# A change to a kernel

A Trainium2 kernel in raw Bass. Each change is traced through the code before it is run; then its result is given, and at the end why.

## The inputs

From the reference program:

~~~python
kernel_name = 'mk_prb_d2_jaxref_r8_0fd839'
~~~

The reference program's inputs, by name, type and shape:

~~~text
L0_attn_x: float32 [8, 512, 128]
L0_attn_W_qkv: float32 [128, 384]
L0_attn_W_proj: float32 [128, 128]
L0_attn_b_proj: float32 [128]
L0_attn_lambda_q1: float32 [4]
L0_attn_lambda_k1: float32 [4]
L0_attn_lambda_q2: float32 [4]
L0_attn_lambda_k2: float32 [4]
L0_attn_subln_w: float32 [8]
L0_ffn_weight: float32 [128, 128]
L0_ffn_bias: float32 [128]
L1_attn_w_qkv: float32 [128, 384]
L1_attn_w_proj: float32 [128, 128]
L1_ffn_k0: bool [256, 512]
L1_ffn_k1: bool [512, 512]
L1_ffn_k2: bool [512, 128]
L1_ffn_s0: float32 []
L1_ffn_s1: float32 []
L1_ffn_s2: float32 []
~~~

## The kernel

This version passes the check below. Parts that the changes do not touch are left out, as marked.

~~~python
from contextlib import ExitStack
import numpy as np
import concourse.bass as bass
from concourse import mybir
ALU = mybir.AluOpType
ACT = mybir.ActivationFunctionType
AX = mybir.AxisListType
F32 = mybir.dt.float32
F32R = mybir.dt.float32r
BF16 = mybir.dt.bfloat16
I32 = mybir.dt.int32
U8 = mybir.dt.uint8
P = 128
NSEQ, N, D = 8, 512, 128
T = N // P
H, HD = 16, 8
STEPS = 16
PARTS = 2
DQK = (4, 8)
ROWS = tuple(PARTS * PARTS * d for d in DQK)
TILES = (4, 2)
TILE_ROWS = (32, 64)
HEADS = (2 * H, H)
SCALE = (4 ** -0.5, 8 ** -0.5)
BOUND = (60.0, 84.0)
NORM_LIMIT = tuple(b * b * (1 - 2.0 ** -6) for b in BOUND)
VW = HD + 1
VHEAD = 2 * VW
VROW = (H - 1) * VHEAD + 32 + 2
FF = 512
NF = FF // P
BLOCK = 32
FP6_MAX = 7.5
SCALE_EPS = 1e-30
EPS = 1e-5
FLT_MAX = float(np.finfo(np.float32).max)
SQUARE_CLAMP = 2e19
LAMBDA_INIT = 0.8 - 0.6 * float(np.exp(-0.3 * 12))
RSQRT_SEED = float(0x5F3759DF)
NEWTON = 3
RSQRT_OPS = 2 + 3 * NEWTON
RSQRT_HALF = 2 + 3
WARM = 60
ORDER = ([("A", 0), ("B", 0), ("A", 1), ("B", 1), ("C", 0)] + [(kind, b - (kind == "C")) for b in range(2, 6) for kind in "ABC"]
         + [("A", 6), ("B", 6), ("A", 7), ("B", 7), ("C", 5), ("C", 6), ("C", 7)])
UNITS = len(ORDER)
INDEX = {unit: u for u, unit in enumerate(ORDER)}
TAKER = dict(x_t0="dve", x_t1="dve", q0="dve", k0="dve", v0="dve", q1="dve", k1="dve", v1="dve",
             qk_norm0="dve", qk_norm1="dve", w_t="dve", quant_t="dve", quant_mm="dve", regroup="dve", out_t0="act", out_t1="act",
             project0="dve", project1="dve", ff0="act", ff1="act", ff1_b="act", ff2="act", ff2_b="act", ff_t="dve")
PE_ONLY = ("ff1", "ff2")
PROLOGUE = [*(("norm0", 0, part) for part in range(5)), ("x_t0", 0), ("q0", 0), ("k0", 0), ("v0", 0), ("qk_norm0", 0), ("exact0", 0)]
OWN_BANK = {("q0", 0): 4, ("k0", 0): 5, ("v0", 0): None}
FIRST = [
    {0: [("setup", 0)], 4: [("quant_w", 0)], 6: [("quant", 0, 0), ("quant", 0, 1)],
     7: [("w_t", 0), ("quant", 0, 2), ("quant", 0, 3)], 8: [("quant", 0, 4)], 9: [("take", 0, "A", 0), ("quant", 0, 5)],
     10: [("quant", 0, 6), ("regroup", 0, "A", 0)], 11: [("quant_t", 0), ("norm0", 1, 0), ("norm0", 1, 1)],
     12: [("bias", 0), ("quant_mm", 0)], 14: [("norm0", 1, 2), ("norm0", 1, 3)]},
    {0: [("norm0", 1, 4), ("x_t0", 1), ("q0", 1)], 1: [("take", 0, "A", 1), ("k0", 1)], 2: [("regroup", 0, "A", 1), ("qk_norm0", 1)],
     3: [("quant", 1, 0)], 4: [("v0", 1), ("quant", 1, 1), ("quant", 1, 2)], 6: [("quant", 1, 3)], 7: [("quant", 1, 4)],
     8: [("quant", 1, 5)], 9: [("exact0", 1), ("take", 0, "B", 0), ("quant", 1, 6)], 10: [("regroup", 0, "B", 0)],
     11: [("quant_t", 1)], 12: [("bias", 1)], 13: [("quant_mm", 1)]},
    {1: [("take", 0, "B", 1), ("regroup", 0, "B", 1), ("combine", 0, 0)],
     3: [("combine", 0, 1), ("combine", 0, 2), ("combine", 0, 3)], 5: [("combine", 0, 4), ("combine", 0, 5)], 6: [("out_t0", 0)],
     7: [("project0", 0), ("norm1", 0, 0)], 8: [("norm1", 0, 1)], 9: [("take", 1, "A", 0), ("norm1", 0, 2), ("norm1", 0, 3)],
     10: [("regroup", 1, "A", 0)], 11: [("norm1", 0, 4)], 12: [("x_t1", 0)], 13: [("q1", 0)],
     14: [("rope", 0, "q", 0), ("rope", 0, "q", 1), ("ff0", 0, 0)], 15: [("k1", 0)]},
    {0: [("take", 1, "A", 1), ("rope", 0, "k", 0)], 1: [("v1", 0)], 2: [("rope", 0, "k", 1), ("regroup", 1, "A", 1)],
     3: [("qk_norm1", 0), ("norm0", 2, 0)], 5: [("exact1", 0), ("ff0", 0, 1), ("norm0", 2, 1)], 6: [("ff0", 0, 2), ("ff0", 0, 3)],
     7: [("norm0", 2, 2), ("norm0", 2, 3)], 8: [("norm0", 2, 4), ("x_t0", 2)], 9: [("take", 1, "B", 0), ("q0", 2)],
     10: [("regroup", 1, "B", 0)], 11: [("k0", 2)], 12: [("ff1", 0, 0)],
     13: [("quant", 2, 0), ("quant", 2, 1), ("quant", 2, 2), ("quant", 2, 3), ("ff1_b", 0, 0)], 14: [("ff1", 0, 1), ("quant", 2, 4)],
     15: [("ff1_b", 0, 1), ("quant", 2, 5), ("quant", 2, 6)]},
    {1: [("ff1", 0, 2), ("take", 1, "B", 1), ("ff1_b", 0, 2)], 2: [("regroup", 1, "B", 1)],
     3: [("quant_t", 2), ("bias", 2), ("combine", 1, 0), ("combine", 1, 1), ("combine", 1, 2)], 4: [("quant_mm", 2)],
# ... lines 76 to 80 left out
LOOP = [
# ... lines 82 to 96 left out
LAST = [
# ... lines 98 to 128 left out
EPILOGUE = [("take", 7, "C", 1), ("regroup", 7, "C", 1), ("out_t1", 7), ("project1", 7)]
def of_body(table, b):
    return {s: [(name, b + off, *args) for name, off, *args in items] for s, items in table.items()}
TABLE = [*FIRST, *(of_body(table, b) for b in range(2, 6) for table in LOOP), *LAST]
def is_job(item):
    return item[0] in TAKER and item[0] not in PE_ONLY
def taker(item):
    return "act" if item == ("v0", 0) else TAKER[item[0]]
class Plan:
    def __init__(self):
        self.made, self.taken, self.before = {}, {}, {}
# ... lines 140 to 150 left out
PLAN = Plan()
class Unit:
    def __init__(self, u):
        self.u = u
        self.kind, self.b = ORDER[u]
        self.layer = 1 if self.kind == "C" else 0
        self.first_step = STEPS * u
        self.v = (0 if self.b in (0, 7) else 1) if self.layer == 0 else 1 if self.b in (5, 7) else 0
        self.stack = "D" if (self.kind, self.b) == ("C", 6) else self.kind
        self.times = 0 if self.stack == "D" else self.b - (self.stack == "C" and self.b == 7)
    def pairs(self, s):
        return [(2 * (self.first_step + s) + half) % 3 for half in range(2)]
    def slot(self, s):
        return (self.first_step + s) % 3
def values_free(layer, b):
    U = Unit(INDEX["C" if layer else "A", b])
    earlier = [u for u in range(U.u) if Unit(u).v == U.v]
    return STEPS * (earlier[-1] + 1) if earlier else 0
def rows(ap, n):
    return ap.unsqueeze(len(ap.shape)).broadcast_to(list(ap.shape) + [n])
def two_layers(nc, x_in, w_qkv0, w_proj0, b_proj0, lq1, lk1, lq2, lk2, subln, w_ffn0, b_ffn0,
               w_qkv1, w_proj1, k0, k1, k2, s0, s1, s2, rope, out):
    with ExitStack() as ctx:
        def sb(name, shape, dt):
            return ctx.enter_context(nc.sbuf_tensor(name, shape, dt))
        def sem(name):
            return ctx.enter_context(nc.semaphore(name))
        ps_s = ctx.enter_context(nc.psum_tensor("ps_s", [P, 6, N], F32))
        ps_pv = ctx.enter_context(nc.psum_tensor("ps_pv", [P, N], F32))
        ps_misc = ctx.enter_context(nc.psum_tensor("ps_misc", [P, N], F32))
# ... lines 181 to 189 left out
        xn = sb("xn", [P, T, D], F32)
# ... lines 191 to 194 left out
        quant = sb("quant", [P, N], F32)
        quant_t = sb("quant_t", [P, N], F32)
# ... lines 197 to 207 left out
        w1_v = sb("w1_v", [P, D], F32)
        raw = heads[:].rearrange("p a t d -> p (a t d)")
        w0_raw, w1_raw, wf_raw = raw[:, 0:2 * D], raw[:, 2 * D:4 * D], raw[:, 4 * D:5 * D]
        w0_qk = sb("w0_qk", [P, 2, D], F32)
        w1_qk = sb("w1_qk", [P, 2, D], F32)
        wp0 = sb("wp0", [P, D], F32)
        wp1 = sb("wp1", [P, D], F32)
        wf_t = sb("wf_t", [P, D], F32)
        k0_u8 = pv_sb[:, 0:2 * FF // 4].bitcast(U8).rearrange("p (a f) -> p a f", a=2)
        k1_u8 = quant_t[:].bitcast(U8).rearrange("p (a f) -> p a f", a=NF)
        k2_u8 = pv_sb[:, 2 * FF // 4:2 * FF // 4 + NF * D // 4].bitcast(U8).rearrange("p (a f) -> p a f", a=NF)
# ... lines 219 to 221 left out
        trig = sb("trig", [P, 2, N], F32)
        bias = sb("bias", [P, 2, D], F32)
        lam_in = sb("lam_in", [P, 4, 4], F32)
        small = sb("small", [P, 24], F32)
        sub_col = sb("sub_col", [P, 1], F32)
        s_bc = sb("s_bc", [P, 3], F32)
# ... lines 228 to 238 left out
        parts_dram = nc.dram_tensor("parts_dram", [16, 2, 4, P, N], F32, kind="Internal").ap()
        x_loaded = sem("x_loaded")
        waits_passed = sem("waits_passed")
        w0_loaded = sem("w0_loaded")
        w_loaded = sem("w_loaded")
# ... lines 244 to 246 left out
        setup_ops = sem("setup_ops")
# ... lines 248 to 261 left out
        quant_ops = sem("quant_ops")
# ... lines 263 to 280 left out
        LN_OPS = 7 + RSQRT_OPS
        SPLIT_OPS = 2
        ROPE_OPS = 3
        QUANT_OPS = 13
        QUANT_AT = (0, 3, 4, 6, 8, 10, 12, 13)
        COMBINE_OPS = 7 + RSQRT_OPS
        SHIFT_OPS = 2
        BOUND_OPS = 8
        GEN_USES = tuple(n * T + 1 for n in HEADS)
        W_DMAS = 19
        SETUP_FOR_PE, SETUP_OPS = 5, 23
        K_ONES = 16 * 6
        WRITTEN = (16 * 2, 16 * 3)
        LOADED = (16 * 2 * TILES[0], 16 * 2 * TILES[1])
        HALF_LOADED = 16 * 3 * TILES[1]
        SHIFTED, HALF_SHIFTED = 16 * PARTS, 16 * PARTS * TILES[1]
        TAKEN = dict(dve=job_taken, act=job_taken_act)
        def wait(eng, s, value):
            if value > 0:
                eng.wait_ge(s, value)
        def wait_taken(eng, item):
            e, n = PLAN.taken[item]
            eng.wait_ge(TAKEN[e], n)
        def own_instruction(eng):
            eng.sem_inc(waits_passed, 1)
        def operands(U):
            if U.stack == "C":
                return q_c, k_c, 0, 8
            return q_ab, k_ab, (4 if U.stack == "B" else 0), (8 if U.stack == "D" else 4)
        def flag_of(layer, b):
            p = b + 8 * layer
            return flags[0:1, p:p + 1]
        def bank_of(item):
            if item in OWN_BANK:
                return ps_pv[:] if OWN_BANK[item] is None else ps_s[:, OWN_BANK[item], :]
            return ps_misc[:]
        def write_q(eng, layer, b):
            eng.wait_ge(split_ops[layer], (2 * b + 1) * SPLIT_OPS)
            own_instruction(eng)
            for a in (0, 2):
                eng.dma_start(parts_of(layer, b, 0)[:, a:a + 2], qk_parts[:, 0].bitcast(F32)).then_inc(parts_written[layer][0], 16)
        def write_k(eng, layer, b):
            eng.wait_ge(split_ops[layer], (2 * b + 2) * SPLIT_OPS)
            own_instruction(eng)
            eng.dma_start(parts_of(layer, b, 1)[:, 0:2], qk_parts[:, 1].bitcast(F32)).then_inc(parts_written[layer][1], 16)
            eng.dma_start(parts_of(layer, b, 1)[:, 2:3], qk_parts[:, 1, 1:2].bitcast(F32)).then_inc(parts_written[layer][1], 16)
            eng.dma_start(parts_of(layer, b, 1)[:, 3:4], qk_parts[:, 1, 0:1].bitcast(F32)).then_inc(parts_written[layer][1], 16)
        def parts_of(layer, b, i):
            return parts_dram[b + 8 * layer, i].rearrange("a p n -> p a n")
        def group(U, half):
            return U.stack if half is None else "DE"[half]
        def load(eng, U, i, half=None):
            layer, d = U.layer, DQK[U.layer]
            dst = operands(U)[i]
            slot, n = operands(U)[2:]
            eng.wait_ge(parts_written[layer][i], WRITTEN[i] * (U.b + 1))
            own_instruction(eng)
            src = parts_dram[U.b + 8 * layer, i]
            if layer == 0:
                src = src.rearrange("a (d s g l) n -> s g (a d) l n", d=d, s=2, g=TILES[0])[0 if U.kind == "A" else 1]
            else:
                src = src.rearrange("a (d g l) n -> g (a d) l n", d=d, g=TILES[1])
            first, n = (0, n) if half is None else (n // 2 * half, n // 2)
            for g in range(TILES[layer]):
                r = TILE_ROWS[layer] * g
                eng.dma_start(dst[r:r + ROWS[layer], slot + first:slot + first + n].bitcast(F32),
                              src[g, :, first:first + n]).then_inc(qk_loaded[group(U, half)], 16)
        def load_shift(eng, U, half=None):
            layer = U.layer
            q = operands(U)[0]
            slot, n = operands(U)[2:]
            eng.wait_ge(shift_ops[layer], SHIFT_OPS * (U.b + 1))
            own_instruction(eng)
            h0 = H if U.kind == "B" else 0
            for i in range(PARTS):
                if half is None:
                    eng.dma_start(q[ROWS[layer] + i::TILE_ROWS[layer], slot:slot + n].bitcast(F32),
                                  shift[h0:h0 + H, i, :].bitcast(F32)).then_inc(shift_loaded[U.stack], 16)
                    continue
                for g in range(TILES[layer]):
                    r, h = TILE_ROWS[layer] * g + ROWS[layer] + i, n * g + n // 2 * half
                    eng.dma_start(q[r:r + 1, n // 2 * half:n // 2 * (half + 1)].bitcast(F32),
                                  shift[h:h + n // 2, i, :].bitcast(F32)).then_inc(shift_loaded[group(U, half)], 16)
        def unit(kind, b):
            return Unit(INDEX[kind, b])
        def own_values(place):
            return v_aug[:, place, :, 0:H * VHEAD].rearrange("p t (h e) -> p t h e", h=H)[:, :, :, VW:VW + HD]
        block = ctx.enter_context(nc.Block())
        @block.sync
        def _(sp):
            x_dram = x_in.rearrange("b (p t) d -> b p (t d)", t=T)
            sp.dma_start(x_all[:, 0], x_dram[0].rearrange("p (t d) -> p t d", t=T)).then_inc(x_loaded, 16)
            sp.dma_start(w0_raw, w_qkv0[:, 0:2 * D]).then_inc(w0_loaded, 16)
            sp.dma_start(w0_v[:], w_qkv0[:, 2 * D:3 * D]).then_inc(w0_loaded, 16)
            sp.dma_start(w1_raw, w_qkv1[:, 0:2 * D]).then_inc(w_loaded, 16)
            sp.dma_start(w1_v[:], w_qkv1[:, 2 * D:3 * D]).then_inc(w_loaded, 16)
            sp.dma_start(wf_raw, w_ffn0).then_inc(w_loaded, 16)
            sp.dma_start(bias[:, 0, :], b_proj0.partition_broadcast(P)).then_inc(w_loaded, 16)
            sp.dma_start(bias[:, 1, :], b_ffn0.partition_broadcast(P)).then_inc(w_loaded, 16)
            for i, v in enumerate((lq1, lk1, lq2, lk2)):
                sp.dma_start(lam_in[:, i, :], v.partition_broadcast(P)).then_inc(w_loaded, 16)
            sp.dma_start(wp0[:], w_proj0).then_inc(w_loaded, 16)
            sp.dma_start(wp1[:], w_proj1).then_inc(w_loaded, 16)
            for i, v in enumerate((s0, s1, s2)):
                sp.dma_start(s_bc[:, i:i + 1], v.partition_broadcast(P)).then_inc(w_loaded, 16)
            sp.dma_start(k0_u8, k0.rearrange("(a p) f -> p a f", p=P)).then_inc(w_loaded, 16)
            sp.dma_start(k1_u8, k1.rearrange("(a p) f -> p a f", p=P)).then_inc(w_loaded, 16)
            sp.dma_start(k2_u8, k2.rearrange("(a p) f -> p a f", p=P)).then_inc(w_loaded, 16)
            sp.dma_start(trig[:], rope.rearrange("c p n -> p c n")).then_inc(w_loaded, 16)
            sp.dma_start(sub_col[:], subln).then_inc(w_loaded, 16)
            def load_qk(U):
                load(sp, U, 0)
                load(sp, U, 1)
            def scores_done(U):
                sp.wait_ge(scores_made, 2 * U.first_step)
            def writes(layer, b):
                write_q(sp, layer, b)
                write_k(sp, layer, b)
            write_q(sp, 0, 0)
            load(sp, unit("A", 0), 0)
            load_shift(sp, unit("A", 0))
            load_qk(unit("B", 0))
            load_shift(sp, unit("B", 0))
            for b in range(1, NSEQ):
                sp.dma_start(x_all[:, b], x_dram[b].rearrange("p (t d) -> p t d", t=T)).then_inc(x_loaded, 16)
            writes(0, 1)
            scores_done(unit("B", 0))
            load_qk(unit("A", 1))
            load_shift(sp, unit("A", 1))
            scores_done(unit("A", 1))
            load_qk(unit("B", 1))
            load_shift(sp, unit("B", 1))
            writes(1, 0)
            load_qk(unit("C", 0))
            load_shift(sp, unit("C", 0))
            writes(0, 2)
            scores_done(unit("B", 1))
            load_qk(unit("A", 2))
            load_shift(sp, unit("A", 2))
            scores_done(unit("C", 0))
            load_qk(unit("B", 2))
# ... lines 422 to 446 left out
            for half in range(2):
                scores_done(unit("B", 7) if half == 0 else unit("C", 5))
                U = unit("C", 6)
# ... lines 450 to 461 left out
        def _(pool):
# ... lines 463 to 473 left out
            def split_xn(b):
                wait_taken(pool, ("x_t1", b))
                own_instruction(pool)
                nc.gpsimd.tensor_copy(xn_hi, xn_t[:]).then_inc(xn_split, 1)
                pool.wait_ge(xn_split, 2 * b + 1)
                nc.gpsimd.tensor_tensor(xn_lo, xn_t[:], xn_hi.bitcast(F32), ALU.subtract).then_inc(xn_split, 1)
            def store(b):
                wait_taken(pool, ("project1", b))
                own_instruction(pool)
                pool.dma_start(out[b].rearrange("(p t) d -> p t d", t=T), x_all[:, b]).then_inc(stored, 16)
            def move_values(b):
                wait_taken(pool, ("v1", b))
                pool.wait_ge(pv_made, values_free(1, b))
                nc.gpsimd.tensor_copy(own_values(unit("C", b).v), x_all[:, b - 5].rearrange("p t (h e) -> p t h e", h=H)).then_inc(v_moved, 1)
            def run(items):
                for name, b, *_ in items:
                    if name == "v_move":
                        move_values(b)
                    elif name == "x_t1":
                        split_xn(b)
                    elif name == "project1":
                        store(b)
# ... lines 496 to 498 left out
            run(EPILOGUE)
            pool.wait_ge(stored, 16 * NSEQ)
        @block.scalar
        def _(act):
            def job(item):
                if not is_job(item) or PLAN.taken[item][0] != "act":
                    return
                name, b = item[:2]
                act.wait_ge(job_made, PLAN.made[item])
                if name in ("out_t0", "out_t1"):
                    nc.scalar.copy(out_t[:], ps_misc[:]).then_inc(job_taken_act, 1)
                elif name in ("ff0", "ff1_b"):
                    wait(act, ff_split, 2 * (2 * NF * b + (0 if name == "ff0" else NF) + item[2]))
                    nc.scalar.activation(ff_out[:], ps_misc[:], ACT.Relu).then_inc(job_taken_act, 1)
                elif name == "ff2_b":
                    nc.scalar.mul(ff_out[:], ps_misc[:], small[:, 14:15]).then_inc(job_taken_act, 1)
# ... lines 515 to 520 left out
            for i in range(2):
                for m in range(2):
                    src = w0_raw[:, i * D:(i + 1) * D].rearrange("p (s l g d) -> p s d g l", s=2, l=4, g=4)
                    dst = w0_qk[:, i, :].rearrange("p (d s g l) -> p s d g l", d=4, s=2, g=4)
                    nc.scalar.copy(dst[:, m], src[:, m]).then_inc(w0_made, 1)
            act.wait_ge(job_made, PLAN.made["x_t0", 0])
            nc.scalar.copy(xn_t[:, N // 2:], ps_s[:, 1, N // 2:]).then_inc(first_half, 1)
            for i, name in enumerate(("q0", "k0")):
                act.wait_ge(job_made, PLAN.made[name, 0])
                nc.scalar.copy(qk_parts[:, i, 0, :], bank_of((name, 0))).then_inc(first_hi, 1)
            act.wait_ge(job_made, PLAN.made["v0", 0])
            act.wait_ge(v_ones_made, 2)
            nc.scalar.copy(own_values(0), bank_of(("v0", 0)).rearrange("p (t h e) -> p t h e", t=T, h=H)).then_inc(job_taken_act, 1)
            write_k(act, 0, 0)
            load(act, unit("A", 0), 1)
            for u in range(UNITS):
                U = Unit(u)
                for s in range(STEPS):
                    S = U.first_step + s
                    for half in range(2):
                        pair = U.pairs(s)[half]
                        wait(act, pv_made, S - 2)
                        act.wait_ge(scores_made, 2 * S + half + 1)
                        nc.scalar.activation(probs[:, U.slot(s), 2 * half:2 * half + 2], ps_s[:, 2 * pair:2 * pair + 2], ACT.Exp,
                                             scale=SCALE[U.layer]).then_inc(exps_made, 1)
                    if (u, s) == (0, 3):
                        act.wait_ge(lam_summed, 1)
                        nc.scalar.activation(small[:, 4:6], small[:, 2:4], ACT.Exp).then_inc(lam_exped, 1)
                    for item in TABLE[u].get(s, []):
                        job(item)
            for item in EPILOGUE:
                job(item)
        @block.tensor
        def _(pe):
            def transposes(dst, src):
                for t in range(T):
                    ins = nc.tensor.transpose(dst[:, t * P:(t + 1) * P], src(t), ident[:])
                return ins
            def products(ps, w, hi, lo, start, stop):
                nc.tensor.matmul(ps, w, hi, start=start, stop=False)
                return nc.tensor.matmul(ps, w, lo, start=False, stop=stop)
            def job(item):
                name, b, *args = item
                ps = bank_of(item)
                def after(*earlier):
                    wait_taken(pe, earlier)
                if PLAN.before[item] is not None:
                    e, n = PLAN.before[item]
                    pe.wait_ge(TAKEN[e], n)
                layer = 1 if name[-1] == "1" else 0
                if name == "w_t":
                    pe.wait_ge(setup_ops, SETUP_OPS)
                    pe.wait_ge(quant_ops, QUANT_OPS)
                    ins = nc.tensor.transpose(ps[:, 0:P], quant[:, 0:P], ident[:])
                elif name in ("x_t0", "x_t1"):
                    pe.wait_ge(norm_ops[layer], (b + 1) * LN_OPS)
                    if item == ("x_t0", 0):
                        for t in range(T):
                            ins = nc.tensor.transpose((ps if t < T // 2 else ps_s[:, 1, :])[:, t * P:(t + 1) * P], xn[:, t, :], ident[:])
                    else:
                        ins = transposes(ps, lambda t: xn[:, t, :])
                elif name in ("q0", "k0", "q1", "k1"):
                    after("x_t" + name[1], b)
                    if item == ("q0", 0):
                        pe.wait_ge(first_half, 1)
                        pe.wait_ge(w0_made, 4)
                    w = (w0_qk if layer == 0 else w1_qk)[:, 0 if name[0] == "q" else 1, :]
                    ins = nc.tensor.matmul(ps, w, xn_t[:], start=True, stop=True)
                elif name in ("v0", "v1"):
                    after("x_t" + name[1], b)
                    w = (w0_v if layer == 0 else w1_v)[:]
                    for t in range(T):
                        ins = nc.tensor.matmul(ps[:, t * P:(t + 1) * P], xn_t[:, t * P:(t + 1) * P], w, start=True, stop=True)
                elif name in ("qk_norm0", "qk_norm1"):
                    pe.wait_ge(bound_ops[layer], BOUND_OPS * b + 2)
                    if item == ("qk_norm0", 0):
                        pe.wait_ge(setup_ops, SETUP_FOR_PE)
                    for i in range(2):
                        ins = nc.tensor.matmul(ps[32 * i:32 * i + 32, :], head_sel[:, layer, :], qk_sq[:, i, :], start=True, stop=True)
                elif name == "quant_t":
                    pe.wait_ge(quant_ops, (b + 2) * QUANT_OPS)
                    ins = transposes(ps, lambda t: quant[:, t * P:(t + 1) * P])
                elif name == "quant_mm":
                    after("quant_t", b)
                    after("w_t", 0)
                    for t in range(T):
                        ins = nc.tensor.matmul(ps[:, t * P:(t + 1) * P], quant_t[:, t * P:(t + 1) * P], wf_t[:],
                                               start=True, stop=True)
                elif name == "ff0":
                    f = args[0]
                    pe.wait_ge(xn_split, 2 * (b + 1))
                    ins = products(ps, k0_w[:, f * P:(f + 1) * P], xn_hi, xn_lo, True, True)
                elif name in ("ff1", "ff1_b"):
                    c = slice(args[0] * P, (args[0] + 1) * P)
                    pe.wait_ge(ff_split, 2 * (2 * NF * b + NF))
                    for f in ((0, 1) if name == "ff1" else (2, 3)):
# ... lines 617 to 624 left out
                elif name == "regroup":
                    pe.wait_ge(pv_taken, 2 * INDEX[args[0], b] + args[1] + 1)
                    ins = transposes(ps, lambda t: pv_sb[:, t * P:(t + 1) * P])
                elif name == "out_t0":
# ... lines 629 to 640 left out
            def heads_within(layer, b):
                pe.wait_ge(bound_ops[layer], BOUND_OPS * (b + 1))
                own_instruction(pe)
                return pe.value_load(flag_of(layer, b))
            def exact_max(layer, b, holds):
# ... lines 646 to 648 left out
                with pe.If(holds != 32):
# ... lines 650 to 662 left out
                    pe.wait_ge(gen_taken[layer], base + T * n)
                    transposes(ps, lambda t: row_max[:, t * n:t * n + P]).then_inc(gen_made[layer], 1)
                    pe.wait_ge(gen_taken[layer], base + GEN_USES[layer])
                with pe.Else():
                    pe.sem_inc(gen_made[layer], GEN_USES[layer])
            def scores(U, s):
                S = U.first_step + s
# ... lines 670 to 682 left out
            def pv(U, s):
                S = U.first_step + s
# ... lines 685 to 698 left out
            def run(items, holds=None):
                for item in items:
                    if item[0] in TAKER:
                        job(item)
                    elif item[0] in ("exact0", "exact1"):
                        exact_max(int(item[0][-1]), item[1], holds)
# ... lines 705 to 710 left out
            for u in range(UNITS):
                U = Unit(u)
# ... lines 713 to 732 left out
        def _(dve):
            last = []
            def settled():
                if last:
                    dve.wait_ge(*last)
# ... lines 738 to 753 left out
            def layer_norm(layer, b, part):
                ops, base = norm_ops[layer], b * LN_OPS
                xc = tmp[:, 0, :].rearrange("p (t d) -> p t d", t=T)
                sq = tmp[:, 1, :].rearrange("p (t d) -> p t d", t=T)
                st = [stat[:, i, 0:T] for i in range(6)]
                settled()
                if part == 0:
                    x = x_all[:, b]
                    own_instruction(dve)
                    nc.vector.tensor_reduce(st[0], x, AX.X, ALU.add).then_inc(ops, 1)
                    dve.wait_ge(ops, base + 1)
                    nc.vector.tensor_scalar(st[1], st[0], 1.0 / D, None, ALU.mult).then_inc(ops, 1)
                    dve.wait_ge(ops, base + 2)
                    nc.vector.tensor_tensor(xc, x, rows(st[1], D), ALU.subtract).then_inc(ops, 1)
                    n = 3
                elif part == 1:
                    nc.vector.tensor_tensor(sq, xc, xc, ALU.mult).then_inc(ops, 1)
                    dve.wait_ge(ops, base + 4)
                    nc.vector.tensor_reduce(st[0], sq, AX.X, ALU.add).then_inc(ops, 1)
                    dve.wait_ge(ops, base + 5)
                    nc.vector.tensor_scalar(st[2], st[0], 1.0 / D, EPS, ALU.mult, ALU.add).then_inc(ops, 1)
                    n = 6
                elif part in (2, 3):
                    n = rsqrt(st[2], st[3], st[4], st[5], stat_i[:, 0:T], ops, base, 6, part - 2)
                else:
                    nc.vector.tensor_tensor(xn[:], xc, rows(st[3], D), ALU.mult).then_inc(ops, 1)
                    n = LN_OPS
                last[:] = ops, base + n
            def quantise(occ, x, F, part):
                base = occ * QUANT_OPS
                nb = F // BLOCK
                amax, sc, r = (q_blk[:, i, 0:nb] for i in range(3))
                xs, p2, t = (tmp[:, i, 0:F] for i in range(3))
                blk = lambda a: a.rearrange("p (b e) -> p b e", e=BLOCK)
                done = [QUANT_AT[part]]
                settled()
                def step(ins):
                    ins.then_inc(quant_ops, 1)
                    done[0] += 1
                    last[:] = quant_ops, base + done[0]
                    dve.wait_ge(*last)
                if part == 0:
                    step(nc.vector.tensor_reduce(amax, blk(x), AX.X, ALU.max, apply_absolute_value=True))
                    step(nc.vector.tensor_scalar(sc, amax, 1.0 / FP6_MAX, SCALE_EPS, ALU.mult, ALU.max))
                    step(nc.vector.reciprocal(r, sc))
                elif part == 1:
                    step(nc.vector.tensor_tensor(blk(xs), blk(x), rows(r, BLOCK), ALU.mult))
                elif part == 2:
                    step(nc.vector.tensor_scalar(p2.bitcast(I32), xs.bitcast(I32), 0x7F800000, None, ALU.bitwise_and))
                    step(nc.vector.tensor_scalar(p2, p2, 1.0, None, ALU.max))
                elif part == 3:
                    step(nc.vector.scalar_tensor_tensor(t, p2, 1.5 * 2.0 ** 20, xs, ALU.mult, ALU.add))
                    step(nc.vector.scalar_tensor_tensor(t, p2, -1.5 * 2.0 ** 20, t, ALU.mult, ALU.add))
                elif part == 4:
                    step(nc.vector.tensor_tensor(xs, t, xs, ALU.subtract))
                    step(nc.vector.scalar_tensor_tensor(xs, p2, 1.0 / 16, xs, ALU.mult, ALU.is_le))
                elif part == 5:
                    step(nc.vector.scalar_tensor_tensor(xs, p2, 1.0 / 8, xs, ALU.mult, ALU.mult))
                    step(nc.vector.tensor_tensor(t, t, xs, ALU.subtract))
                else:
                    step(nc.vector.tensor_tensor(blk(quant[:, 0:F]), blk(t), rows(sc, BLOCK), ALU.mult))
                assert done[0] == QUANT_AT[part + 1]
            def combine(b, part):
                base = b * COMBINE_OPS
                first, second = (heads[:, i].rearrange("p t d -> p (t d)") for i in range(2))
                o, sq, res = tmp[:, 0, :], tmp[:, 1, :], quant[:]
                st = [stat[:, i, :] for i in range(6)]
                settled()
                if part == 0:
                    nc.vector.scalar_tensor_tensor(o, second, small[:, 8:9], first, ALU.mult, ALU.add).then_inc(combine_ops, 1)
                    dve.wait_ge(combine_ops, base + 1)
                    nc.vector.tensor_scalar(sq, o, SQUARE_CLAMP, -SQUARE_CLAMP, ALU.min, ALU.max).then_inc(combine_ops, 1)
                    n = 2
                elif part == 1:
                    nc.vector.scalar_tensor_tensor(sq, sq, 1.0 / 16, sq, ALU.mult, ALU.mult).then_inc(combine_ops, 1)
                    n = 3
                elif part == 2:
                    nc.vector.tensor_reduce(st[0], sq.rearrange("p (h e) -> p h e", e=HD), AX.X, ALU.add).then_inc(combine_ops, 1)
                    dve.wait_ge(combine_ops, base + 4)
                    nc.vector.tensor_scalar(st[2], st[0], 1.0 / HD, EPS / 16, ALU.mult, ALU.add).then_inc(combine_ops, 1)
                    n = 5
                elif part == 3:
                    n = rsqrt(st[2], st[3], st[4], st[5], stat_i[:], combine_ops, base, 5, 0)
                elif part == 4:
                    n = rsqrt(st[2], st[3], st[4], st[5], stat_i[:], combine_ops, base, 5, 1)
                    dve.wait_ge(combine_ops, base + n)
                    nc.vector.scalar_tensor_tensor(st[3], st[0], FLT_MAX / 16, st[3], ALU.is_le, ALU.mult).then_inc(combine_ops, 1)
                    n += 1
                else:
                    nc.vector.tensor_tensor(res.rearrange("p (h e) -> p h e", e=HD), o.rearrange("p (h e) -> p h e", e=HD),
                                            rows(st[3], HD), ALU.mult).then_inc(combine_ops, 1)
                    n = COMBINE_OPS
                last[:] = combine_ops, base + n
            def square(layer, b, i):
                hi = qk_parts[:, i, 0, :].bitcast(F32)
                nc.vector.tensor_tensor(qk_sq[:, i, :], hi, hi, ALU.mult).then_inc(bound_ops[layer], 1)
                last[:] = bound_ops[layer], BOUND_OPS * b + i + 1
            finished = [0]
            preps = [[0, 0], [0, 0]]
            def parts_free(layer, i):
                for other in range(2):
                    wait(dve, parts_written[other][i], WRITTEN[i] * preps[other][i])
                preps[layer][i] += 1
            def rope(b, which, part):
                i = "qk".index(which)
                u, v = tmp[:, 0, :], tmp[:, 1, :]
# ... lines 860 to 862 left out
                if part == 0:
                    nc.vector.tensor_tensor(v, v, trig[:, 1, :], ALU.mult).then_inc(rope_ops, 1)
                    dve.wait_ge(rope_ops, at + 2)
                    nc.vector.tensor_tensor(u, u, v, ALU.add).then_inc(rope_ops, 1)
# ... lines 867 to 873 left out
            def split_ff(name, b, f):
                hi, lo = ((h0_hi, h0_lo) if name == "ff0" else (h1_hi, h1_lo))
                hi, lo = hi[:, f, :], lo[:, f, :]
                n = 2 * (2 * NF * b + (0 if name == "ff0" else NF) + f)
                wait_taken(dve, (name, b, f))
                settled()
                nc.vector.tensor_copy(hi, ff_out[:]).then_inc(ff_split, 1)
                dve.wait_ge(ff_split, n + 1)
                nc.vector.tensor_tensor(lo, ff_out[:], hi.bitcast(F32), ALU.subtract).then_inc(ff_split, 1)
                last[:] = ff_split, n + 2
            def job(item):
# ... lines 885 to 898 left out
                def taken(ins):
                    ins.then_inc(job_taken, 1)
                    last[:] = job_taken, n
# ... lines 902 to 909 left out
                elif name in ("q0", "k0", "q1", "k1"):
# ... lines 911 to 929 left out
                    else:
                        u, v = tmp[:, 0, :], tmp[:, 1, :]
                        nc.vector.tensor_tensor(u, ps, trig[:, 0, :], ALU.mult).then_inc(rope_ops, 1)
                        taken(nc.vector.stream_shuffle(v, ps, [(r + H) % 32 for r in range(32)]))
                elif name == "v1" and b in (5, 6):
# ... lines 935 to 964 left out
                elif name == "regroup":
                    kind, pr = args
                    G = 2 * INDEX[kind, b] + pr
# ... lines 968 to 1017 left out
            def add_bias(b):
                settled()
                two = bias[:, 0, :].unsqueeze(1).broadcast_to([P, T, D])
                nc.vector.tensor_tensor(x_all[:, b], x_all[:, b], two, ALU.add).then_inc(bias_added, 1)
                last[:] = bias_added, b + 1
            def take_pair(b, kind, pr):
                u = INDEX[kind, b]
                dve.wait_ge(pv_made, STEPS * u + 8 * (pr + 1))
                settled()
                nc.vector.tensor_copy(pv_sb[:], ps_pv[:]).then_inc(pv_taken, 1)
                last[:] = pv_taken, 2 * u + pr + 1
            done = [0]
            def setup(ins):
                ins.then_inc(setup_ops, 1)
                done[0] += 1
                last[:] = setup_ops, done[0]
            def setup_first():
                dve.wait_ge(pool_made, 2)
                setup(nc.vector.tensor_reduce(head_mask[:, 0:32], ident[:].rearrange("p (d h) -> p h d", h=2 * H), AX.X, ALU.add))
                setup(nc.vector.tensor_reduce(head_mask[:, 32:48], ident[:].rearrange("p (d h) -> p h d", h=H), AX.X, ALU.add))
                settled()
                setup(nc.vector.tensor_copy(head_sel[:, 0, :], head_mask[:, 0:32]))
                setup(nc.vector.tensor_copy(head_sel[:, 1, 0:16], head_mask[:, 32:48]))
                setup(nc.vector.tensor_copy(head_sel[:, 1, 16:32], head_mask[:, 32:48]))
            def setup_rest():
                settled()
                dve.wait_ge(w_loaded, 16 * W_DMAS)
                for i in range(2):
                    setup(nc.vector.tensor_copy(w1_qk[:, i, :].rearrange("p (d g l) -> p d g l", d=HD, g=2),
                                                w1_raw[:, i * D:(i + 1) * D].rearrange("p (l g d) -> p d g l", g=2, d=HD)))
                settled()
                lam = lam_in[:].rearrange("p (a b) e -> p a b e", b=2)
                setup(nc.vector.tensor_tensor(tmp[:, 0, 0:8].rearrange("p (a e) -> p a e", a=2), lam[:, :, 0, :], lam[:, :, 1, :],
                                              ALU.mult))
                settled()
                nc.vector.tensor_reduce(small[:, 2:4], tmp[:, 0, 0:8].rearrange("p (a e) -> p a e", a=2), AX.X,
                                        ALU.add).then_inc(lam_summed, 1)
                setup(nc.vector.tensor_tensor(bias[:, 0, :], bias[:, 0, :], bias[:, 1, :], ALU.add))
                setup(nc.vector.tensor_scalar(wp0[:], wp0[:], sub_col[:, 0:1], (1.0 - LAMBDA_INIT) / 4, ALU.mult, ALU.mult))
                sign, size = small[:, 9:11], small[:, 11:13]
                setup(nc.vector.tensor_scalar(sign, s_bc[:, 0:2], 0.0, 2.0, ALU.is_ge, ALU.mult))
                settled()
                setup(nc.vector.tensor_scalar(sign, sign, 1.0, None, ALU.subtract))
                settled()
                setup(nc.vector.tensor_tensor(size, s_bc[:, 0:2], sign, ALU.mult))
                settled()
                setup(nc.vector.tensor_scalar(small[:, 16:18], sign, 2.0, None, ALU.mult))
                setup(nc.vector.tensor_scalar(small[:, 18:20], sign, -1.0, None, ALU.mult))
                setup(nc.vector.tensor_tensor(small[:, 13:14], small[:, 11:12], small[:, 12:13], ALU.mult))
                settled()
                setup(nc.vector.scalar_tensor_tensor(small[:, 14:15], small[:, 13:14], 4.0, s_bc[:, 2:3], ALU.mult, ALU.mult))
                setup(nc.vector.tensor_tensor(tmp[:, 1, :], k0_u8[:, 0, :], k0_u8[:, 1, :], ALU.subtract))
                settled()
                setup(nc.vector.tensor_scalar(k0_w[:], tmp[:, 1, :], small[:, 16:17], None, ALU.mult))
                setup(nc.vector.tensor_scalar(k1_w[:], k1_u8, small[:, 17:18], small[:, 19:20], ALU.mult, ALU.add))
                setup(nc.vector.tensor_scalar(k2_w[:], k2_u8, 2.0, -1.0, ALU.mult, ALU.add))
                dve.wait_ge(lam_exped, 1)
                setup(nc.vector.tensor_tensor(small[:, 6:7], small[:, 5:6], small[:, 4:5], ALU.subtract))
                settled()
                setup(nc.vector.tensor_scalar(small[:, 8:9], small[:, 6:7], LAMBDA_INIT, None, ALU.subtract))
                settled()
                dve.wait_ge(x_loaded, 16 * NSEQ)
                assert done[0] == SETUP_OPS, done[0]
            def run(items):
                for item in items:
                    name, b, *args = item
                    if is_job(item):
                        job(item)
                    elif name in ("norm0", "norm1"):
                        layer_norm(int(name[-1]), b, *args)
                    elif name == "quant":
                        quantise(b + 1, xn[:].rearrange("p t d -> p (t d)"), N, *args)
                    elif name == "quant_w":
                        for part in range(7):
                            quantise(0, wf_raw, D, part)
                    elif name == "combine":
                        combine(b, *args)
                    elif name in ("exact0", "exact1"):
                        exact_max(int(name[-1]), b)
                    elif name == "rope":
                        rope(b, *args)
                    elif name == "bias":
                        add_bias(b)
                    elif name == "take":
                        take_pair(b, *args)
                    elif name == "setup":
                        setup_rest()
            nc.vector.memset(shift[:].bitcast(F32), 1.0).then_inc(ones_made, 1)
            for layer in range(2):
                dve.sem_inc(gen_taken[layer], 1)
            setup_first()
            dve.wait_ge(x_loaded, 16)
            run(PROLOGUE)
            for u in range(UNITS):
                for s in range(STEPS):
                    run(TABLE[u].get(s, []))
            run(EPILOGUE)
def rope_table():
    inv_freq = (1.0 / np.float32(10000.0) ** (np.arange(0, HD, 2, dtype=np.float32) / np.float32(HD))).astype(np.float32)
    token = (np.arange(P)[None, :] * T + np.arange(T)[:, None]).reshape(-1).astype(np.float32)
    angle = (token[None, :] * inv_freq[:, None]).astype(np.float32).astype(np.float64)
    table = np.stack([np.cos(angle), np.sin(angle)]).astype(np.float32)
    table = np.repeat(table, 2 * H, axis=1)
    even = np.arange(P) // H % 2 == 0
    table[1, even] = -table[1, even]
    return np.ascontiguousarray(table)
_INS = ['L0_attn_x', 'L0_attn_W_qkv', 'L0_attn_W_proj', 'L0_attn_b_proj', 'L0_attn_lambda_q1', 'L0_attn_lambda_k1',
        'L0_attn_lambda_q2', 'L0_attn_lambda_k2', 'L0_attn_subln_w', 'L0_ffn_weight', 'L0_ffn_bias', 'L1_attn_w_qkv',
        'L1_attn_w_proj', 'L1_ffn_k0', 'L1_ffn_k1', 'L1_ffn_k2', 'L1_ffn_s0', 'L1_ffn_s1', 'L1_ffn_s2', 'rope']
def kernel(**inputs):
# ... lines 1128 to 1132 left out
    given['L0_attn_subln_w'] = _np.tile(_np.asarray(given['L0_attn_subln_w']), H).reshape(P, 1)
# ... lines 1134 to 1136 left out
    arrays, args = {}, []
    for name in _INS:
        a = _np.ascontiguousarray(given[name])
        arrays[f"in_{name}_dram"] = a
        args.append(nc.dram_tensor(f"in_{name}_dram", a.shape, _mybir.dt.from_np(a.dtype), kind="ExternalInput").ap())
    out = nc.dram_tensor("out_0_dram", (NSEQ, N, D), _mybir.dt.float32, kind="ExternalOutput").ap()
# ... lines 1143 to 1146 left out
~~~

## The check

Each version is built for the chip and then run in the instruction-level simulator with its race detector on. The run must end, and the outputs must be finite and agree with the reference within bounds. A version can fail by a data race, a semaphore race, a deadlock, NaN or inf, wrong values, a read of memory that it has not written, or a refusal by the build. The simulator fills memory that was never written with NaN and refuses most reads of bytes that still belong to an earlier tile.

## Change 1, to the kernel above

~~~diff
--- before.py
+++ after.py
@@ -49,14 +49,15 @@
              qk_norm0="dve", qk_norm1="dve", w_t="dve", quant_t="dve", quant_mm="dve", regroup="dve", out_t0="act", out_t1="act",
              project0="dve", project1="dve", ff0="act", ff1="act", ff1_b="act", ff2="act", ff2_b="act", ff_t="dve")
 PE_ONLY = ("ff1", "ff2")
-PROLOGUE = [*(("norm0", 0, part) for part in range(5)), ("x_t0", 0), ("q0", 0), ("k0", 0), ("v0", 0), ("qk_norm0", 0), ("exact0", 0)]
+PROLOGUE = [*(("norm0", 0, part) for part in range(5)), ("x_t0", 0), ("select", 0), ("q0", 0), ("k0", 0), ("v0", 0),
+            ("qk_norm0", 0), ("exact0", 0)]
 OWN_BANK = {("q0", 0): 4, ("k0", 0): 5, ("v0", 0): None}
 FIRST = [
-    {0: [("setup", 0)], 4: [("quant_w", 0)], 6: [("quant", 0, 0), ("quant", 0, 1)],
-     7: [("w_t", 0), ("quant", 0, 2), ("quant", 0, 3)], 8: [("quant", 0, 4)], 9: [("take", 0, "A", 0), ("quant", 0, 5)],
-     10: [("quant", 0, 6), ("regroup", 0, "A", 0)], 11: [("quant_t", 0), ("norm0", 1, 0), ("norm0", 1, 1)],
+    {0: [("quant", 0, 0), ("quant", 0, 1)], 1: [("quant", 0, 2), ("quant", 0, 3)], 2: [("quant", 0, 4), ("quant", 0, 5)],
+     5: [("setup", 0)], 6: [("quant", 0, 6)], 7: [("quant_t", 0)], 8: [("quant_w", 0)], 9: [("take", 0, "A", 0)],
+     10: [("w_t", 0), ("regroup", 0, "A", 0)], 11: [("norm0", 1, 0), ("norm0", 1, 1)],
      12: [("bias", 0), ("quant_mm", 0)], 14: [("norm0", 1, 2), ("norm0", 1, 3)]},
-    {0: [("norm0", 1, 4), ("x_t0", 1), ("q0", 1)], 1: [("take", 0, "A", 1), ("k0", 1)], 2: [("regroup", 0, "A", 1), ("qk_norm0", 1)],
+    {0: [("norm0", 1, 4), ("x_t0", 1), ("q0", 1), ("lambda", 0)], 1: [("take", 0, "A", 1), ("k0", 1)], 2: [("regroup", 0, "A", 1), ("qk_norm0", 1)],
      3: [("quant", 1, 0)], 4: [("v0", 1), ("quant", 1, 1), ("quant", 1, 2)], 6: [("quant", 1, 3)], 7: [("quant", 1, 4)],
      8: [("quant", 1, 5)], 9: [("exact0", 1), ("take", 0, "B", 0), ("quant", 1, 6)], 10: [("regroup", 0, "B", 0)],
      11: [("quant_t", 1)], 12: [("bias", 1)], 13: [("quant_mm", 1)]},
@@ -372,22 +373,6 @@
             sp.dma_start(x_all[:, 0], x_dram[0].rearrange("p (t d) -> p t d", t=T)).then_inc(x_loaded, 16)
             sp.dma_start(w0_raw, w_qkv0[:, 0:2 * D]).then_inc(w0_loaded, 16)
             sp.dma_start(w0_v[:], w_qkv0[:, 2 * D:3 * D]).then_inc(w0_loaded, 16)
-            sp.dma_start(w1_raw, w_qkv1[:, 0:2 * D]).then_inc(w_loaded, 16)
-            sp.dma_start(w1_v[:], w_qkv1[:, 2 * D:3 * D]).then_inc(w_loaded, 16)
-            sp.dma_start(wf_raw, w_ffn0).then_inc(w_loaded, 16)
-            sp.dma_start(bias[:, 0, :], b_proj0.partition_broadcast(P)).then_inc(w_loaded, 16)
-            sp.dma_start(bias[:, 1, :], b_ffn0.partition_broadcast(P)).then_inc(w_loaded, 16)
-            for i, v in enumerate((lq1, lk1, lq2, lk2)):
-                sp.dma_start(lam_in[:, i, :], v.partition_broadcast(P)).then_inc(w_loaded, 16)
-            sp.dma_start(wp0[:], w_proj0).then_inc(w_loaded, 16)
-            sp.dma_start(wp1[:], w_proj1).then_inc(w_loaded, 16)
-            for i, v in enumerate((s0, s1, s2)):
-                sp.dma_start(s_bc[:, i:i + 1], v.partition_broadcast(P)).then_inc(w_loaded, 16)
-            sp.dma_start(k0_u8, k0.rearrange("(a p) f -> p a f", p=P)).then_inc(w_loaded, 16)
-            sp.dma_start(k1_u8, k1.rearrange("(a p) f -> p a f", p=P)).then_inc(w_loaded, 16)
-            sp.dma_start(k2_u8, k2.rearrange("(a p) f -> p a f", p=P)).then_inc(w_loaded, 16)
-            sp.dma_start(trig[:], rope.rearrange("c p n -> p c n")).then_inc(w_loaded, 16)
-            sp.dma_start(sub_col[:], subln).then_inc(w_loaded, 16)
             def load_qk(U):
                 load(sp, U, 0)
                 load(sp, U, 1)
@@ -396,13 +381,32 @@
             def writes(layer, b):
                 write_q(sp, layer, b)
                 write_k(sp, layer, b)
+            def load_weights():
+                sp.dma_start(w1_raw, w_qkv1[:, 0:2 * D]).then_inc(w_loaded, 16)
+                sp.dma_start(w1_v[:], w_qkv1[:, 2 * D:3 * D]).then_inc(w_loaded, 16)
+                sp.dma_start(wf_raw, w_ffn0).then_inc(w_loaded, 16)
+                sp.dma_start(bias[:, 0, :], b_proj0.partition_broadcast(P)).then_inc(w_loaded, 16)
+                sp.dma_start(bias[:, 1, :], b_ffn0.partition_broadcast(P)).then_inc(w_loaded, 16)
+                for i, v in enumerate((lq1, lk1, lq2, lk2)):
+                    sp.dma_start(lam_in[:, i, :], v.partition_broadcast(P)).then_inc(w_loaded, 16)
+                sp.dma_start(wp0[:], w_proj0).then_inc(w_loaded, 16)
+                sp.dma_start(wp1[:], w_proj1).then_inc(w_loaded, 16)
+                for i, v in enumerate((s0, s1, s2)):
+                    sp.dma_start(s_bc[:, i:i + 1], v.partition_broadcast(P)).then_inc(w_loaded, 16)
+                sp.dma_start(k0_u8, k0.rearrange("(a p) f -> p a f", p=P)).then_inc(w_loaded, 16)
+                sp.dma_start(k1_u8, k1.rearrange("(a p) f -> p a f", p=P)).then_inc(w_loaded, 16)
+                sp.dma_start(k2_u8, k2.rearrange("(a p) f -> p a f", p=P)).then_inc(w_loaded, 16)
+                sp.dma_start(trig[:], rope.rearrange("c p n -> p c n")).then_inc(w_loaded, 16)
+                sp.dma_start(sub_col[:], subln).then_inc(w_loaded, 16)
             write_q(sp, 0, 0)
             load(sp, unit("A", 0), 0)
             load_shift(sp, unit("A", 0))
-            load_qk(unit("B", 0))
-            load_shift(sp, unit("B", 0))
+            load_weights()
             for b in range(1, NSEQ):
                 sp.dma_start(x_all[:, b], x_dram[b].rearrange("p (t d) -> p t d", t=T)).then_inc(x_loaded, 16)
+                if b == 1:
+                    load_qk(unit("B", 0))
+                    load_shift(sp, unit("B", 0))
             writes(0, 1)
             scores_done(unit("B", 0))
             load_qk(unit("A", 1))
@@ -543,7 +547,7 @@
                         act.wait_ge(scores_made, 2 * S + half + 1)
                         nc.scalar.activation(probs[:, U.slot(s), 2 * half:2 * half + 2], ps_s[:, 2 * pair:2 * pair + 2], ACT.Exp,
                                              scale=SCALE[U.layer]).then_inc(exps_made, 1)
-                    if (u, s) == (0, 3):
+                    if (u, s) == (1, 0):
                         act.wait_ge(lam_summed, 1)
                         nc.scalar.activation(small[:, 4:6], small[:, 2:4], ACT.Exp).then_inc(lam_exped, 1)
                     for item in TABLE[u].get(s, []):
@@ -569,8 +573,8 @@
                     pe.wait_ge(TAKEN[e], n)
                 layer = 1 if name[-1] == "1" else 0
                 if name == "w_t":
-                    pe.wait_ge(setup_ops, SETUP_OPS)
-                    pe.wait_ge(quant_ops, QUANT_OPS)
+                    pe.wait_ge(setup_ops, SETUP_OPS - 2)
+                    pe.wait_ge(quant_ops, 2 * QUANT_OPS)
                     ins = nc.tensor.transpose(ps[:, 0:P], quant[:, 0:P], ident[:])
                 elif name in ("x_t0", "x_t1"):
                     pe.wait_ge(norm_ops[layer], (b + 1) * LN_OPS)
@@ -598,7 +602,7 @@
                     for i in range(2):
                         ins = nc.tensor.matmul(ps[32 * i:32 * i + 32, :], head_sel[:, layer, :], qk_sq[:, i, :], start=True, stop=True)
                 elif name == "quant_t":
-                    pe.wait_ge(quant_ops, (b + 2) * QUANT_OPS)
+                    pe.wait_ge(quant_ops, (b + 2 if b else 1) * QUANT_OPS)
                     ins = transposes(ps, lambda t: quant[:, t * P:(t + 1) * P])
                 elif name == "quant_mm":
                     after("quant_t", b)
@@ -759,6 +763,8 @@
                 settled()
                 if part == 0:
                     x = x_all[:, b]
+                    if (layer, b) == (0, 1):
+                        dve.wait_ge(x_loaded, 16 * NSEQ)
                     own_instruction(dve)
                     nc.vector.tensor_reduce(st[0], x, AX.X, ALU.add).then_inc(ops, 1)
                     dve.wait_ge(ops, base + 1)
@@ -1032,6 +1038,7 @@
                 done[0] += 1
                 last[:] = setup_ops, done[0]
             def setup_first():
+                settled()
                 dve.wait_ge(pool_made, 2)
                 setup(nc.vector.tensor_reduce(head_mask[:, 0:32], ident[:].rearrange("p (d h) -> p h d", h=2 * H), AX.X, ALU.add))
                 setup(nc.vector.tensor_reduce(head_mask[:, 32:48], ident[:].rearrange("p (d h) -> p h d", h=H), AX.X, ALU.add))
@@ -1071,12 +1078,13 @@
                 setup(nc.vector.tensor_scalar(k0_w[:], tmp[:, 1, :], small[:, 16:17], None, ALU.mult))
                 setup(nc.vector.tensor_scalar(k1_w[:], k1_u8, small[:, 17:18], small[:, 19:20], ALU.mult, ALU.add))
                 setup(nc.vector.tensor_scalar(k2_w[:], k2_u8, 2.0, -1.0, ALU.mult, ALU.add))
+                assert done[0] == SETUP_OPS - 2, done[0]
+            def setup_lambda():
+                settled()
                 dve.wait_ge(lam_exped, 1)
                 setup(nc.vector.tensor_tensor(small[:, 6:7], small[:, 5:6], small[:, 4:5], ALU.subtract))
                 settled()
                 setup(nc.vector.tensor_scalar(small[:, 8:9], small[:, 6:7], LAMBDA_INIT, None, ALU.subtract))
-                settled()
-                dve.wait_ge(x_loaded, 16 * NSEQ)
                 assert done[0] == SETUP_OPS, done[0]
             def run(items):
                 for item in items:
@@ -1086,10 +1094,10 @@
                     elif name in ("norm0", "norm1"):
                         layer_norm(int(name[-1]), b, *args)
                     elif name == "quant":
-                        quantise(b + 1, xn[:].rearrange("p t d -> p (t d)"), N, *args)
+                        quantise(b + 1 if b else 0, xn[:].rearrange("p t d -> p (t d)"), N, *args)
                     elif name == "quant_w":
                         for part in range(7):
-                            quantise(0, wf_raw, D, part)
+                            quantise(1, wf_raw, D, part)
                     elif name == "combine":
                         combine(b, *args)
                     elif name in ("exact0", "exact1"):
@@ -1100,12 +1108,15 @@
                         add_bias(b)
                     elif name == "take":
                         take_pair(b, *args)
+                    elif name == "select":
+                        setup_first()
                     elif name == "setup":
                         setup_rest()
+                    elif name == "lambda":
+                        setup_lambda()
             nc.vector.memset(shift[:].bitcast(F32), 1.0).then_inc(ones_made, 1)
             for layer in range(2):
                 dve.sem_inc(gen_taken[layer], 1)
-            setup_first()
             dve.wait_ge(x_loaded, 16)
             run(PROLOGUE)
             for u in range(UNITS):
~~~

### Trace

1. The hunks, in order.
- PROLOGUE gains ("select", 0) after x_t0. FIRST[0] is reordered: quant of b=0 parts 0–5 at steps 0–2, setup at 5, part 6 at 6, quant_t at 7, quant_w at 8, w_t at 10. FIRST[1] step 0 gains ("lambda", 0). Touches tmp, quant, ps_misc, quant_ops, setup_ops.
- The w_loaded DMAs leave the head of the SP stream.
- They return as `load_weights()` after `load_shift(sp, unit("A", 0))`; the B0 loads follow x_all[:, 1]. Touches views of heads, pv_sb, quant_t; w_loaded, x_loaded, qk_loaded.
- The lambda Exp on ACT moves from (0, 3) to (1, 0): small[:, 2:6], lam_summed, lam_exped.
- w_t waits on setup_ops 21 and quant_ops 26.
- quant_t for b=0 waits on quant_ops 13.
- layer_norm (0, 1) part 0 waits on x_loaded 128.
- setup_first gains `settled()`.
- setup_rest is cut; setup_lambda takes the last two ops; the closing `settled()` and x_loaded wait go.
- quantise occurrence numbers of b=0 and the weight swap; run() dispatches the new names.

2. Do the counts fit? setup_first issues 5 counted ops. setup_rest issues 2 (w1_qk), 1 (lam product), bias, wp0, sign, sign, size, small[16:18], small[18:20], small[13:14], small[14:15], the k0 difference, k0_w, k1_w, k2_w: 2+1+13 = 16, total 21 = SETUP_OPS − 2. setup_lambda adds 2, giving 23. Both asserts hold. W_DMAS: 5+4+2+3+3+2 = 19, so w_loaded ends at 304.
quant_ops: b=0 has base 0 and ends at 13; the weight has base 13 and ends at 26; b=1 has occurrence 2, base 26, and quant_t waits (1+2)·13 = 39; b=7 has base 104 and waits 117. The numbering is gapless.

3. Does setup_rest now land inside an open quantise? Yes: part 5 runs at step 2, setup at step 5, part 6 at step 6. quantise binds `xs, p2, t = (tmp[:, i, 0:F] for i in range(3))`. setup_rest writes `tmp[:, 0, 0:8]` and `tmp[:, 1, :]`, that is xs and p2. Part 6 reads `blk(t)` and `rows(sc, BLOCK)`, so tmp[:, 2] and q_blk[:, 1]. setup_rest writes neither, so the values survive. Part 5's reads of xs and p2 are complete, since every `step` ends in `dve.wait_ge(*last)`.

4. Are setup's own tmp accesses ordered? The lam_summed reduce reads tmp[:, 0, 0:8] and is not recorded in `last`. DVE used to wait on lam_exped before anything rewrote tmp[:, 0]; that wait has moved to unit 1. The next writer of tmp[:, 0, 0:128] is quant_w part 1 at step 8. Between them DVE waits on later ops of its own: setup_ops through `settled()`, then quant_ops 13 to 16. The Trainium skill, page "PSUM — Partial Sum Buffer", gives the VectorE queue as strict FIFO, but that is issue order; the evidence here is the dozen completion waits on later DVE ops, which leaves a small doubt about the detector only. Part 6 begins with `settled()` on setup_ops 21, covering the k0_w read of tmp[:, 1] before quant_w part 2 rewrites it.

5. Is k1_u8 read before quant_t is overwritten? `k1_u8 = quant_t[:].bitcast(U8)`. k1_w is op 20 of setup at step 5. Part 6 at step 6 settles on 21, and the DVE taker of quant_t comes at step 7. The DMA into those bytes is covered by `dve.wait_ge(w_loaded, 16 * W_DMAS)`. Closed by that `settled()`. k0_u8 and k2_u8 lie in pv_sb, first written by take at step 9, also after op 21.

6. Is quant overwritten while PE still transposes it? PE's quant_t for b=0 reads all four 128-column blocks of quant after quant_ops 13. quant_w part 6 at step 8 writes quant[:, 0:128]. Between them DVE runs job(("quant_t", 0)) at step 7, which copies the PSUM result. The body of DVE's job is left out, so its wait on job_made is not printed; the taker role in TAKER puts it between the two accesses. w_t then reads quant[:, 0:128] after quant_ops 26, and the next writer is b=1 part 6 in unit 1 step 9, long after DVE takes w_t at step 10. quant_mm at step 12 waits `after("quant_t", b)` and `after("w_t", 0)`.

7. wf_raw and w1_raw are views of heads. The first regroup taker is at step 10; quant_w reads wf_raw at step 8 with waits up to 26, and the w1_raw copies are at step 5. wf_raw has landed by the 304 wait at step 5. The late DMAs write raw[:, 256:640] while w0_raw is raw[:, 0:256]: disjoint from ACT's reads.

8. Is x_loaded raced? DVE waits for 16 before the prologue. x_all[:, 1] is issued after write_q, which waits on split_ops, produced by DVE after that wait; 16 can only mean the first DMA. The next wait is the full 128 at unit 0 step 11, before norm0 b=1. Between step 5 and step 11 no item reads x_all[:, 1:]; bias at step 12 touches b=0. All later readers on DVE follow the 128 wait.

9. Can the new SP order deadlock? SP: write_q needs the q0 split; load A0 q needs parts_written 32; load_shift needs shift_ops 2, tied to b=0 work whose lines are left out but whose position relative to SP is unchanged. Then weights, then x_all[:, 1], then `load_qk(unit("B", 0))`, needing parts_written[0][0] ≥ 32 and [0][1] ≥ 48 from ACT's write_k in its prologue. Then x 2..7. None of these waits needs setup_rest or norm0 b=1, so 304 and 128 are reached. No prologue reader of w_loaded data appears: q0, k0 and v0 use w0_loaded data.

10. select in the prologue: it is not in TAKER, so `is_job` is false and PE's run skips it; Pool's run is never given the prologue. It follows the x_t0 taker and precedes q0. PE's qk_norm0 waits setup_ops 5, issued by DVE before it waits on that job. `settled()` only waits on an op already issued. pool_made is raised in lines left out.

11. The lambda chain: lam_summed rises in unit 0 step 5, so ACT's wait at (1, 0) is met. ACT reaches that point after the step-0 exps of unit 1, global step 16, which need scores 33 and 34 and pv_made 14. DVE stops in setup_lambda after taking q0 of b=1. Does PE need later DVE work to issue those scores? PE's loop is left out. The next DVE items are take A pair 1 and k0 at step 1, after unit 1's step-0 scores in table order; B0 operands come from SP without DVE help. No printed cycle. small[:, 8:9] is first read by combine in unit 2 step 1, after many completion waits on later DVE ops. PE's w_t never needs 23, so it does not depend on lambda.

12. Weighing. Counts fit, the tmp interleaving spares t and sc, and the aliased buffers are read before they are overwritten. The riskiest new access is the taker's write of quant_t over k1_u8 one step after part 6, closed by `settled()` on setup_ops 21 at the head of quantise. Remaining doubt: a possible cycle at setup_lambda through PE's unprinted loop, then a possible detector report on tmp[:, 0, 0:8]. Neither follows from printed lines. The version is expected to pass.

Verdict before the run: it passes the check (chance of passing: 80 in 100).

### Result

The version passed the check. It also gave the right result on a Trainium2 chip.

## Why change 1 passed

A near version deadlocked:

~~~text
DeadlockException: Deadlock detected!
simulate(): machine quiescent with 8 timeline(s) still parked — deadlock:
  Core 0: DVE waits for an instruction of its own.
  The program has branches, so an instruction said to be still to come may never run.
  Core 0: DVE is stuck at I-10083 (TensorScalarPtr, kernel.py:803): quant_ops (Sem128) is 1 and must be >= 14. DVE I-10083 (TensorScalarPtr, kernel.py:803) would add 1, but DVE is stuck at it; 115 more instructions would add to it.
[cut]
~~~

From that version to this one:

~~~diff
--- before.py
+++ after.py
@@ -55,6 +55,6 @@
 FIRST = [
     {0: [("quant", 0, 0), ("quant", 0, 1)], 1: [("quant", 0, 2), ("quant", 0, 3)], 2: [("quant", 0, 4), ("quant", 0, 5)],
-     5: [("setup", 0)], 6: [("quant_w", 0)], 7: [("w_t", 0)], 8: [("quant", 0, 6)], 9: [("take", 0, "A", 0)],
-     10: [("regroup", 0, "A", 0)], 11: [("quant_t", 0), ("norm0", 1, 0), ("norm0", 1, 1)],
+     5: [("setup", 0)], 6: [("quant", 0, 6)], 7: [("quant_t", 0)], 8: [("quant_w", 0)], 9: [("take", 0, "A", 0)],
+     10: [("w_t", 0), ("regroup", 0, "A", 0)], 11: [("norm0", 1, 0), ("norm0", 1, 1)],
      12: [("bias", 0), ("quant_mm", 0)], 14: [("norm0", 1, 2), ("norm0", 1, 3)]},
     {0: [("norm0", 1, 4), ("x_t0", 1), ("q0", 1), ("lambda", 0)], 1: [("take", 0, "A", 1), ("k0", 1)], 2: [("regroup", 0, "A", 1), ("qk_norm0", 1)],
@@ -575,5 +575,5 @@
                 if name == "w_t":
                     pe.wait_ge(setup_ops, SETUP_OPS - 2)
-                    pe.wait_ge(quant_ops, QUANT_OPS)
+                    pe.wait_ge(quant_ops, 2 * QUANT_OPS)
                     ins = nc.tensor.transpose(ps[:, 0:P], quant[:, 0:P], ident[:])
                 elif name in ("x_t0", "x_t1"):
@@ -603,5 +603,5 @@
                         ins = nc.tensor.matmul(ps[32 * i:32 * i + 32, :], head_sel[:, layer, :], qk_sq[:, i, :], start=True, stop=True)
                 elif name == "quant_t":
-                    pe.wait_ge(quant_ops, (b + 2) * QUANT_OPS)
+                    pe.wait_ge(quant_ops, (b + 2 if b else 1) * QUANT_OPS)
                     ins = transposes(ps, lambda t: quant[:, t * P:(t + 1) * P])
                 elif name == "quant_mm":
@@ -1095,8 +1095,8 @@
                         layer_norm(int(name[-1]), b, *args)
                     elif name == "quant":
-                        quantise(b + 1, xn[:].rearrange("p t d -> p (t d)"), N, *args)
+                        quantise(b + 1 if b else 0, xn[:].rearrange("p t d -> p (t d)"), N, *args)
                     elif name == "quant_w":
                         for part in range(7):
-                            quantise(0, wf_raw, D, part)
+                            quantise(1, wf_raw, D, part)
                     elif name == "combine":
                         combine(b, *args)
~~~

The fragile place is the absolute count on `quant_ops`. `quantise` sets `base = occ * QUANT_OPS`, and every `step` ends in `dve.wait_ge(*last)` on `base + done[0]`, a value only DVE's own increments can reach. The rule comes from the code: occurrence numbers must follow DVE's issue order.

The near version ran the quantise of b=0 first but kept `quantise(b + 1, ...)`. Its base was 1 × 13 = 13. The first `tensor_reduce` raised `quant_ops` to 1, then DVE waited for 14. That is the message: "quant_ops (Sem128) is 1 and must be >= 14", with DVE stuck at I-10083, one of the instructions that would add to it (1 done + 1 + 115 = 117 = 9 × 13). In the kernel before the change the same line was safe because `quant_w` ran first as occurrence 0.

This version holds through `b + 1 if b else 0` and `quantise(1, wf_raw, D, part)`: b=0 counts 0 to 13, the weight 13 to 26, b=1 starts at 26. PE follows with 13 for `quant_t` of b=0 and `2 * QUANT_OPS` = 26 for `w_t`. The table also finishes `("quant", 0, 6)` and `quant_t` before `quant_w`, so the ranges do not interleave. In the near table `quant_w` would likely overwrite `t` and `sc` before part 6 reads them (not shown by the run, which deadlocked at step 0).

The trace in hindsight. Step 2 decided it: the ranges 0–13, 13–26, base 26 and final 117 recount correctly and match the near version's fault. Steps 6, 9, 10 and 11 rested on left-out lines: DVE's job wait, `shift_ops`, `pool_made` and PE's loop. Step 7 took the regroup taker as the writer of `heads` without printed lines. The pass settles both doubts of step 12 for the check: no cycle at `setup_lambda`, and no race report on `tmp[:, 0, 0:8]`. Step 12 named the `k1_u8` alias as riskiest; the only failure a run shows lies in the count.

To carry over. When a schedule change reorders calls of a helper that waits on absolute semaphore values formed as occurrence × ops, list the calls in the engine's new issue order. Check that each base equals the increments issued before it, that multi-part calls do not interleave, and that other engines' thresholds moved with them.
